# A change to a kernel

A Trainium2 kernel in raw Bass. Each change is traced through the code before it is run; then its result is given, and at the end why.

## The inputs

From the reference program:

~~~python
kernel_name = 'mk_adj_preln_d2_adj_r2_f3b90c'
~~~

The reference program's inputs, by name, type and shape:

~~~text
x: float32 [8192, 128]
adj: float32 [8192, 8192]
L0_gnn_weight: float32 [128, 128]
L0_gnn_att_weight: float32 [4, 64]
L1_gnn_W_msg: float32 [128, 128]
L1_gnn_b_msg: float32 [128]
L1_gnn_W_ih: float32 [384, 128]
L1_gnn_W_hh: float32 [384, 128]
L1_gnn_b_ih: float32 [384]
L1_gnn_b_hh: float32 [384]
~~~

## The kernel

This version passes the check below. Parts that the changes do not touch are left out, as marked.

~~~python
from contextlib import ExitStack
import numpy as np
import concourse.bass as bass
from concourse import mybir
F32 = mybir.dt.float32
BF16 = mybir.dt.bfloat16
I32 = mybir.dt.int32
ALU = mybir.AluOpType
ACT = mybir.ActivationFunctionType
AX = mybir.AxisListType
P = 128
N, D = 8192, 128
H = 4
F = D // H
T = N // P
G = 4
NG = T // G
ALPHA = 0.2
BIG = 9.0e15
EPS = 1e-5
SLOTS = 4
BITS = 14
IBITS = 10
WORDS = 592
HALF = WORDS // 2
LAST = N - (BITS - 1) * WORDS
CUT = (0, BITS // 2 * WORDS, N)
PIECE = CUT[1]
SEG = [(0, HALF // 2), (HALF // 2, HALF)]
CAND = 4 * 8
LEVELS = 3
K = 16
KR = K - 2
NEI0 = (127 + IBITS) * WORDS
W_DMAS = 4 + 2 * H
B_DMAS = 9
XC = 16
TW = D + H
assert WORDS <= 1 << IBITS and BITS + IBITS <= 24 and WORDS == 2 * HALF and 0 < LAST <= WORDS
def gat_gru_kernel(nc, x, adj, weight, att, W_msg, b_msg, W_ih, W_hh, b_ih, b_hh, out):
    ctx = ExitStack()
    with ctx:
        def sb(name, shape, dt=F32):
            return ctx.enter_context(nc.sbuf_tensor(name, shape, dt))
        def sem(name):
            return ctx.enter_context(nc.semaphore(name))
        wh_table = nc.dram_tensor("wh_table", [N, TW], F32, kind="Internal").ap()
        g_table = nc.dram_tensor("g_table", [N, D], F32, kind="Internal").ap()
# ... lines 49 to 57 left out
        nbr_val = sb("nbr_val", [P, T, 3])
# ... lines 59 to 64 left out
        pid = sb("pid", [P, 1])
        pid_i = sb("pid_i", [P, 1], I32)
        pid1 = sb("pid1", [P, 1])
        ident = sb("ident", [P, P])
# ... lines 69 to 78 left out
        whbar = sb("whbar", [P, D])
        adj_in = sb("adj_in", [P, SLOTS, PIECE])
        ind = sb("ind", [P, 2, N], BF16)
        cand = sb("cand", [P, G, CAND])
        cand_i = sb("cand_i", [P, G, CAND], I32)
        word_i = sb("word_i", [P, G, CAND], I32)
        bits_i = sb("bits_i", [P, G, CAND], I32)
        bits = sb("bits", [P, G, CAND])
        top = sb("top", [P, G, CAND])
        expo = sb("expo", [P, G, CAND], I32)
        taken = sb("taken", [P, G, LEVELS * CAND])
        taken2 = sb("taken2", [P, G, LEVELS * CAND])
        nbr = sb("nbr", [P, G, K])
        first2 = sb("first2", [P, G, 2])
        send = sb("send", [P, G, K])
        rest = sb("rest", [P, G])
        list_end = sb("list_end", [P, G])
        below = sb("below", [P, G, P])
        recv = sb("recv", [P, G, K])
        place = sb("place", [P, G])
        picked = sb("picked", [P, G, KR])
        edge_j = sb("edge_j", [P, G])
        idx = sb("idx", [P, G, 3], I32)
        row_f = sb("row_f", [P, G, 3])
        row_i = sb("row_i", [P, G, 3], I32)
        val_idx = sb("val_idx", [P, G, 3], I32)
        tile_row = sb("tile_row", [P, G])
        tile_low = sb("tile_low", [P, G])
        checks = sb("checks", [P, 4, NG])
        over = sb("over", [P, 10])
        over1 = sb("over1", [P, 1])
        empty = sb("empty", [P, 2 * T])
        over_f = sb("over_f", [1, 1])
        over_i = sb("over_i", [1, 1], I32)
        valid = sb("valid", [P, 2, G, K])
        valid3 = sb("valid3", [P, 2, G, 3])
        sel = sb("sel", [P, 2, G, KR])
        own = sb("own", [P, 2, G, P])
        ownT = sb("ownT", [P, 2, G, P])
        rows_in = sb("rows_in", [P, 2, G, 3, TW])
        vals_in = sb("vals_in", [P, 2, G, 3])
        mask = sb("mask", [P, G, 3])
        cm = sb("cm", [P, G, 3, H + 1])
        cm_rest = sb("cm_rest", [P, G, KR, H + 1])
        pen = sb("pen", [P, G, K])
        logit_c = sb("logit_c", [P, G, K, H])
        cmax = sb("cmax", [P, G, H])
        smax = sb("smax", [P, G, H])
# ... lines 127 to 150 left out
        nmr0 = sb("nmr0", [P, T])
        hsum = sb("hsum", [P, NG])
        hbar = sb("hbar", [P, 1])
        hbar_b = sb("hbar_b", [P, P])
        idx2 = sb("idx2", [P, 2, G, 3], I32)
        arena = adj_in[:, 0, :]
        def carve(k, n=1):
            return arena[:, k * G * D:(k + n) * G * D]
# ... lines 159 to 196 left out
        ps = ctx.enter_context(nc.psum_tensor("ps", [P, 8, 512], F32))
# ... lines 198 to 216 left out
        hT_done = sem("hT_done")
        wh_done = sem("wh_done")
        table_rows = sem("table_rows")
        table_out = [sem(f"table_out{i}") for i in range(2)]
        hbar_done = sem("hbar_done")
        whbar_mm = sem("whbar_mm")
        act_step = sem("act_step")
        dve_step = sem("dve_step")
        ind_done = sem("ind_done")
        pack_done = sem("pack_done")
        seg_done = sem("seg_done")
        rest_done = sem("rest_done")
        off_done = sem("off_done")
        own_done = sem("own_done")
        recv_mm = sem("recv_mm")
        recv_done = sem("recv_done")
        idx_done = sem("idx_done")
        gathered = [sem(f"gathered{i}") for i in range(2)]
        crest_done = sem("crest_done")
        c_mm = sem("c_mm")
        pm_done = sem("pm_done")
        pm_mm = sem("pm_mm")
        pm3_done = sem("pm3_done")
        lg_done = sem("lg_done")
        ex_done = sem("ex_done")
        weighted = sem("weighted")
        agg_mm = sem("agg_mm")
        var2_done = sem("var2_done")
        sd2_done = sem("sd2_done")
        ln2_done = sem("ln2_done")
        h2_done = sem("h2_done")
        h2tr_mm = sem("h2tr_mm")
        h2T_done = sem("h2T_done")
        g_mm = sem("g_mm")
        g_copied = sem("g_copied")
        g_out = [sem(f"g_out{i}") for i in range(2)]
        over_done = sem("over_done")
        over_mm = sem("over_mm")
        passed_pool = sem("passed_pool")
# ... lines 256 to 300 left out
        out_done = [sem(f"out_done{i}") for i in range(2)]
        def tiles(t0, n=G):
            return bass.ds(t0, n)
        def tile_of(a, t):
            return a[:, bass.ds(t, 1), :].rearrange("p o d -> p (o d)")
        def units(m):
            if 2 <= m < 2 * G:
                return (2 * m - 4, 2 * m - 3)
            if 2 * G <= m < 3 * G:
                return (m + G,)
            return ()
        def turn_bank(q):
            return 4 if q % 2 and q < 3 * G else 7
        def schedule(eng, body):
            body(0, 0, "c")
            body(1, 1, "ct")
            body(2, 0, "ctb")
            body(3, 1, "ctbg")
            with eng.Fori(2, NG // 2) as i:
                body(i * 2, 0, "ctbg")
                body(i * 2 + 1, 1, "ctbg")
            body(NG, 0, "tbg")
            body(NG + 1, 1, "bg")
            body(NG + 2, 0, "g")
        with nc.Block() as block:
            @block.sync
            def _(sp):
                def load(tile, half, slot):
                    a, b = CUT[half], CUT[half + 1]
                    sp.dma_start(adj_in[:, slot, 0:b - a], adj[bass.ds(tile * P, P), a:b]).then_inc(adj_sem[slot], 16)
                sp.wait_ge(const_done, 1)
                for h in range(H):
# ... lines 333 to 340 left out
                    load(n // 2, n % 2, n)
                with sp.Fori(0, T // 2 - 1) as i:
                    for n in range(SLOTS):
                        sp.wait_ge(ind_done, i * SLOTS + n + 1)
                        load(i * 2 + 2 + n // 2, n % 2, n)
            @block.gpsimd
            def _(pool):
                nc.gpsimd.iota(iota_i[:], [[1, WORDS]], base=0, channel_multiplier=0)
                nc.gpsimd.iota(pid_i[:], [[0, 1]], base=0, channel_multiplier=1).then_inc(iota_done, 1)
                def gather(par, s):
                    pool.wait_ge(idx_done, s + 1)
                    pool.sem_inc(passed_pool, 1)
                    for t in range(G):
                        for k in range(3):
                            nc.gpsimd.indirect_dma_start(
                                out=rows_in[:, par, t, k, :], out_offset=None, in_=wh_table,
                                in_offset=bass.IndirectOffsetOnAxis(ap=idx[:, t, k:k + 1], axis=0),
                            ).then_inc(gathered[par], 16)
                            nc.gpsimd.indirect_dma_start(
                                out=vals_in[:, par, t, k:k + 1], out_offset=None, in_=adj_values,
                                in_offset=bass.IndirectOffsetOnAxis(ap=val_idx[:, t, k:k + 1], axis=0),
                            ).then_inc(gathered[par], 16)
                def store(q, par):
                    pool.wait_ge(table_rows, q + 1)
                    pool.dma_start(wh_rows[:, tiles(q * G), :], t_buf[:, par]).then_inc(table_out[par], 16)
                with pool.Fori(0, NG // 2) as i:
                    store(i * 2, 0)
                    store(i * 2 + 1, 1)
                for par in range(2):
                    pool.wait_ge(table_out[par], 16 * (NG // 2))
                gather(0, 0)
                gather(1, 1)
                with pool.Fori(1, NG // 2) as i:
                    for par in range(2):
                        pool.wait_ge(agg_mm, i * 2 + par - 1)
                        gather(par, i * 2 + par)
            @block.scalar
            def _(act):
                act.dma_start(wx[:, 0:D], weight).then_inc(w_in, 16)
                act.dma_start(w_raw[:, 0, :], W_msg).then_inc(w_in, 16)
# ... lines 381 to 384 left out
                def deviation0(c):
                    act.wait_ge(var_done, c + 1)
                    nc.scalar.activation(sd0[:, c * XC:(c + 1) * XC], var0[:, c * XC:(c + 1) * XC], ACT.Sqrt, bias=epsc[:, 0:1]) \
                        .then_inc(sd_done, 1)
                def turned0(q):
                    act.wait_ge(htr_done, q + 1)
                    if q >= 2:
                        act.wait_ge(wh_done, q - 1)
                    nc.scalar.activation(hT[:, q % 2].rearrange("p g d -> p (g d)"), ps[:, turn_bank(q), :], ACT.Relu,
                                         accum_out=hsum[:, q:q + 1]).then_inc(hT_done, 1)
                def indicate(s, t, half):
                    tile = s * G + t
                    slot = (2 * t + half) % SLOTS
                    if not isinstance(tile, int) or tile >= 2:
                        act.wait_ge(pack_done, tile - 1)
                    act.wait_ge(adj_sem[slot], (s * 2 + (2 * t + half) // SLOTS + 1) * 16)
                    a, b = CUT[half], CUT[half + 1]
                    nc.scalar.activation(ind[:, t % 2, a:b], adj_in[:, slot, 0:b - a].bitcast(I32), ACT.Relu, bias=1.0, scale=-1.0,
                                         accum_out=empty[:, bass.ds(tile * 2 + half, 1)]).then_inc(ind_done, 1)
                def h2_rows(s):
                    act.wait_ge(ln2_done, s + 1)
                    for t in range(G):
                        ins = nc.scalar.activation(h2[:, t, :],
                                                   tile_of(x1, s * G + t),
                                                   ACT.Relu, bias=nmr1[:, tiles(s * G + t, 1)], scale=rs1[:, tiles(s * G + t, 1)])
                    ins.then_inc(h2_done, 1)
                def h2_columns(s):
                    act.wait_ge(h2tr_mm, s + 1)
                    nc.scalar.copy(hT[:, 0], ps_tr).then_inc(h2T_done, 1)
                def message_out(s, par):
                    act.wait_ge(g_mm, s + 1)
                    if not isinstance(s, int) or s >= 2:
                        act.wait_ge(g_out[par], (s - par) * 8)
                    nc.scalar.copy(g_buf[:, par, :, 0:D], ps_tr).then_inc(g_copied, 1)
                    act.wait_ge(g_copied, s + 1)
                    act.dma_start(g_rows[:, tiles(s * G), :], g_buf[:, par, :, 0:D]).then_inc(g_out[par], 16)
                def spread(s):
                    act.wait_ge(pm_done, s + 1)
                    nc.scalar.copy(pm3[:, :, 0, :], pm[:])
                    nc.scalar.copy(pm3[:, :, 1, :], pm[:])
                    act.wait_ge(pm_mm, s + 1)
                    nc.scalar.copy(pm3[:, :, 2, :], ps_pm).then_inc(pm3_done, 1)
                def received(s):
                    act.wait_ge(recv_mm, s + 1)
                    nc.scalar.copy(recv[:], ps_recv).then_inc(recv_done, 1)
                def exps(s):
                    act.wait_ge(lg_done, s + 1)
                    nc.scalar.activation(ex[:], lg[:], ACT.Exp).then_inc(ex_done, 1)
                def deviation(s):
                    act.wait_ge(var2_done, s + 1)
                    nc.scalar.activation(sd[:], mv[:, :, 1], ACT.Sqrt, bias=epsc[:, 0:1]).then_inc(sd2_done, 1)
                def body(s, par, do):
                    def scan(t, half):
                        indicate(s, t, half)
                        if isinstance(s, int) and s < 2:
                            m = s * 2 * G + 2 * t + half
                            if 2 + m < T // XC:
                                deviation0(2 + m)
                            for q in units(m):
                                turned0(q)
# ... lines 445 to 477 left out
            def _(pe):
# ... lines 479 to 487 left out
                def turn0(q):
                    pe.wait_ge(h_done, q + 1)
                    if q >= 1:
                        pe.wait_ge(hT_done, q if turn_bank(q - 1) == turn_bank(q) else q - 1)
                    for t in range(G):
                        ins = nc.tensor.transpose(ps[:, turn_bank(q), t * P:(t + 1) * P], h_buf[q % 2][:, t, :], ident[:])
                    ins.then_inc(htr_done, 1)
                def project(q):
                    pe.wait_ge(hT_done, q + 1)
                    if q >= 1:
                        pe.wait_ge(table_rows, q)
                    for t in range(G):
                        ins = nc.tensor.matmul(ps[:, 5 + t // 2, (t % 2) * (TW + H):(t % 2 + 1) * (TW + H)], hT[:, q % 2, t, :], wx[:],
                                               start=True, stop=True)
                    ins.then_inc(wh_done, 1)
                def mean_row():
                    pe.wait_ge(hbar_done, 1)
                    pe.wait_ge(table_rows, NG)
                    nc.tensor.matmul(ps[:, 5, 0:D], hbar_b[:], wx[:, 0:D], start=True, stop=True).then_inc(whbar_mm, 1)
                def pack(s, t):
# ... lines 508 to 531 left out
                def rest_logits(s, par, busy):
                    pe.wait_ge(crest_done, s + 1)
                    if busy:
                        pe.wait_ge(recv_done, s + 2)
                    for t in range(G):
                        ins = nc.tensor.matmul(ps_c[:, t].rearrange("p k c -> p (k c)"), ownT[:, par, t, :],
                                               cm_rest[:, t].rearrange("p k c -> p (k c)"), start=True, stop=True)
                    ins.then_inc(c_mm, 1)
                def list_places(s, busy):
                    pe.wait_ge(rest_done, s + 1)
                    if busy:
                        pe.wait_ge(pm3_done, s - 1)
                    nc.tensor.matmul(ps_off, tri[:], rest[:], start=True, stop=True).then_inc(off_done, 1)
                def maxima(s, par):
                    pe.wait_ge(pm_done, s + 1)
                    for t in range(G):
                        ins = nc.tensor.matmul(ps_pm[:, t, :], own[:, par, t, :], pm[:, t, :], start=True, stop=True)
                    ins.then_inc(pm_mm, 1)
                def send_lists(s, par):
                    pe.wait_ge(own_done, s + 1)
                    for t in range(G):
                        ins = nc.tensor.matmul(ps_recv[:, t, :], own[:, par, t, :], send[:, t, :], start=True, stop=True)
                    ins.then_inc(recv_mm, 1)
                def aggregate(s, par):
                    pe.wait_ge(weighted, s + 1)
                    for t in range(G):
                        o = ps[:, 5 + t // 2, (t % 2) * TW:(t % 2 + 1) * TW]
                        nc.tensor.matmul(o, ident[:], rows_in[:, par, t, 0, :], start=True, stop=False)
                        nc.tensor.matmul(o, ident[:], rows_in[:, par, t, 1, :], start=False, stop=False)
                        ins = nc.tensor.matmul(o, ownT[:, par, t, :], rows_in[:, par, t, 2, :], start=False, stop=True)
                    ins.then_inc(agg_mm, 1)
                def message_columns(s):
                    pe.wait_ge(h2_done, s + 1)
                    if not isinstance(s, int) or s >= 1:
                        pe.wait_ge(g_copied, s)
                    for t in range(G):
                        ins = nc.tensor.transpose(ps_tr[:, t, :], h2[:, t, :], ident[:])
                    ins.then_inc(h2tr_mm, 1)
                def message_rows(s):
                    pe.wait_ge(h2T_done, s + 1)
                    for t in range(G):
                        ins = nc.tensor.matmul(ps_tr[:, t, :], hT[:, 0, t, :], wT[:, 0, :], start=True, stop=True)
                    ins.then_inc(g_mm, 1)
# ... lines 575 to 596 left out
                schedule(pe, body)
                pe.wait_ge(over_done, 1)
                nc.tensor.transpose(ps[0:1, 0, 0:P], over1[:], ident[:]).then_inc(over_mm, 1)
            @block.vector
            def _(dve):
                V = nc.vector
                steps = [0]
                def link(ins):
                    steps[0] += 1
                    ins.then_inc(dve_step, 1)
                    dve.wait_ge(dve_step, steps[0])
                def restart():
                    dve.sem_clear(dve_step)
                    steps[0] = 0
# ... lines 611 to 644 left out
                def bias_rows():
                    dve.wait_ge(b_in, B_DMAS * 16)
                    V.tensor_tensor(b_all[:, 0:2 * D], b_raw[:, 0:2 * D], b_raw[:, 3 * D:5 * D], ALU.add)
                    V.tensor_copy(b_all[:, 2 * D:3 * D], b_raw[:, 2 * D:3 * D])
                    link(V.tensor_copy(b_all[:, 3 * D:4 * D], b_raw[:, 5 * D:6 * D]))
                    link(V.tensor_copy(b_hi[:], b_all[:]))
                    link(V.tensor_copy(b_rows[:], b_hi[:]))
                    link(V.tensor_tensor(b_part[:], b_all[:], b_hi[:], ALU.subtract))
                    link(V.tensor_copy(b_lo[:], b_part[:]))
                    link(V.tensor_copy(b_rows[32:64, :], b_lo[32:64, :]))
                    link(V.tensor_tensor(b_part[:], b_part[:], b_lo[:], ALU.subtract))
                    link(V.tensor_copy(b_rows[64:96, :], b_part[64:96, :]))
                def columns_of(a, c):
                    return a[:, c * XC:(c + 1) * XC]
                def variance0(c):
                    dve.wait_ge(x_in[c], 16)
                    for t in range(c * XC, (c + 1) * XC):
                        ins = V.bn_stats(st0[:, t, :], x1[:, t, :])
                    link(ins)
                    st = st0[:, c * XC:(c + 1) * XC, :]
                    mean, half, var = columns_of(mean0, c), columns_of(half0, c), columns_of(var0, c)
                    V.tensor_tensor(half, st[:, :, 1], st[:, :, 4], ALU.subtract)
                    V.tensor_tensor(mean, st[:, :, 1], st[:, :, 4], ALU.add)
                    link(V.tensor_tensor(var, st[:, :, 2], st[:, :, 5], ALU.add))
                    link(V.scalar_tensor_tensor(out=half, in0=half, scalar=0.25, in1=half, op0=ALU.mult, op1=ALU.mult))
                    V.scalar_tensor_tensor(out=var, in0=var, scalar=1.0 / D, in1=half, op0=ALU.mult, op1=ALU.add).then_inc(var_done, 1)
                def norm0(c):
                    dve.wait_ge(sd_done, c + 1)
                    link(V.reciprocal(columns_of(rs0, c), columns_of(sd0, c)))
                    link(V.scalar_tensor_tensor(out=columns_of(nmr0, c), in0=columns_of(mean0, c), scalar=-0.5, in1=columns_of(rs0, c),
                                                op0=ALU.mult, op1=ALU.mult))
                def rows0(q):
                    if q >= 2:
                        dve.wait_ge(htr_done, q - 1)
                    for t in range(G):
                        n = q * G + t
                        ins = V.tensor_scalar(h_buf[q % 2][:, t, :], x1[:, n, :], rs0[:, n:n + 1], nmr0[:, n:n + 1], ALU.mult, ALU.add)
                    ins.then_inc(h_done, 1)
                def table(q):
                    dve.wait_ge(wh_done, q + 1)
                    if q >= 2:
                        dve.wait_ge(table_out[q % 2], (q // 2) * 16)
                    v = ps[:, 5:7, 0:2 * (TW + H)].rearrange("p b (t c) -> p b t c", t=2)
                    V.tensor_copy(parent[:, tiles(q * G), :].rearrange("p (b t) h -> p b t h", b=2), v[:, :, :, TW:TW + H])
                    V.tensor_copy(child[:, tiles(q * G), :].rearrange("p (b t) h -> p b t h", b=2), v[:, :, :, D:TW])
                    V.tensor_copy(t_buf[:, q % 2].rearrange("p (b t) c -> p b t c", b=2), v[:, :, :, 0:TW]) \
                        .then_inc(table_rows, 1)
                def mean_row():
                    dve.wait_ge(hT_done, NG)
                    link(V.tensor_reduce(hbar[:], hsum[:], AX.X, ALU.add))
                    V.tensor_scalar(hbar_b[:], hbar_b[:], hbar[:, 0:1], None, ALU.mult).then_inc(hbar_done, 1)
# ... lines 696 to 713 left out
                def woven(m):
                    for q in units(m):
                        table(q)
                    for q in units(m + 1):
                        if q >= 2:
                            rows0(q)
                    if m == 3 * G - 1:
                        mean_row()
                    if m == 3 * G + 1:
                        bias_rows()
                        dve.wait_ge(whbar_mm, 1)
                        link(V.tensor_copy(whbar[:], ps[:, 5, 0:D]))
                def search(s, t):
                    dve.wait_ge(pack_done, s * G + t + 1)
                    dve.sem_inc(passed_dve, 1)
                    for j in range(4):
                        a, b = SEG[j % 2]
                        ins = V.max(cand[:, t, j * 8:(j + 1) * 8], ps[:, (t % 2) * 2 + j // 2, a:b])
                    ins.then_inc(seg_done, 1)
                def decode(s):
                    dve.wait_ge(seg_done, s * G + G)
                    link(V.tensor_scalar(cand_i[:], cand[:], 0.0, None, ALU.max))
                    V.tensor_scalar(word_i[:], cand_i[:], (1 << IBITS) - 1, None, ALU.bitwise_and)
                    link(V.tensor_scalar(bits_i[:], cand_i[:], ((1 << BITS) - 1) << IBITS, None, ALU.bitwise_and))
                    link(V.tensor_copy(bits[:], bits_i[:]))
                    for n in range(LEVELS):
                        V.tensor_scalar(top[:].bitcast(I32), bits[:].bitcast(I32), 0x7F800000, None, ALU.bitwise_and)
                        link(V.tensor_scalar(expo[:], bits[:].bitcast(I32), 23, None, ALU.logical_shift_right))
                        V.scalar_tensor_tensor(out=taken[:, :, n * CAND:(n + 1) * CAND], in0=expo[:], scalar=float(WORDS),
                                               in1=word_i[:], op0=ALU.mult, op1=ALU.add)
                        link(V.tensor_tensor(bits[:], bits[:], top[:], ALU.subtract))
                    V.tensor_reduce(checks[:, 0, bass.ds(s, 1)], bits[:].rearrange("p g c -> p (g c)"), AX.X, ALU.max)
                    link(V.tensor_reduce(checks[:, 1, bass.ds(s, 1)], cand[:].rearrange("p g (s e) -> p (g s) e", e=8)[:, :, 7],
                                         AX.X, ALU.max))
                def list_neighbours(s, par):
# ... lines 749 to 754 left out
                    for t in range(G):
                        ins = V.max(nbr[:, t, 8:16], taken2[:, t, :])
                    link(ins)
                    V.tensor_scalar(valid[:, par], nbr[:], float(NEI0), None, ALU.is_ge)
                    V.tensor_scalar(send[:, :, 0:KR], nbr[:, :, 2:K], float(NEI0), 0.0, ALU.subtract, ALU.max)
                    link(V.tensor_scalar(first2[:], nbr[:, :, 0:2], float(NEI0), 0.0, ALU.subtract, ALU.max))
                    V.tensor_reduce(checks[:, 2, bass.ds(s, 1)], nbr[:, :, K - 1], AX.X, ALU.max)
                    V.tensor_reduce(rest[:], valid[:, par, :, 2:K], AX.X, ALU.add).then_inc(rest_done, 1)
                def list_edges(s, par):
                    dve.wait_ge(off_done, s + 1)
                    link(V.tensor_copy(send[:, :, KR], ps_off))
                    link(V.tensor_tensor(list_end[:], rest[:], send[:, :, KR], ALU.add))
                    V.tensor_reduce(checks[:, 3, bass.ds(s, 1)], list_end[:], AX.X, ALU.max)
                    for t in range(G):
                        V.tensor_scalar(below[:, t, :], iota[:], send[:, t, KR:KR + 1], None, ALU.is_lt)
                    link(V.memset(place[:], 0.0))
                    for t in range(G):
                        ins = V.scalar_tensor_tensor(out=own[:, par, t, :], in0=iota[:], scalar=list_end[:, t:t + 1],
                                                     in1=below[:, t, :], op0=ALU.is_lt, op1=ALU.subtract)
                    ins.then_inc(own_done, 1)
                def edge_indices(s, par):
                    dve.wait_ge(recv_done, s + 1)
                    V.tensor_scalar(valid3[:, par, :, 2], recv[:, :, K - 1], 0.0, None, ALU.is_gt)
                    V.tensor_copy(valid3[:, par, :, 0:2], valid[:, par, :, 0:2])
                    link(V.tensor_scalar(place[:], recv[:, :, KR], -1.0, pid[:, 0:1], ALU.mult, ALU.add))
                    link(V.tensor_tensor(sel[:, par], iota[:, 0:KR].unsqueeze(1).to_broadcast([P, G, KR]),
                                         place[:].unsqueeze(2).to_broadcast([P, G, KR]), ALU.is_equal))
                    link(V.tensor_tensor(picked[:], sel[:, par], recv[:, :, 0:KR], ALU.mult))
                    V.tensor_copy(idx[:, :, 0:2], first2[:])
                    V.tensor_copy(row_f[:, :, 0], tile_row[:])
                    V.tensor_copy(row_f[:, :, 1], tile_row[:])
                    link(V.tensor_reduce(edge_j[:], picked[:], AX.X, ALU.add))
                    V.tensor_copy(idx[:, :, 2], edge_j[:])
                    V.tensor_copy(edge_row[:, tiles(s * G)], recv[:, :, K - 1])
                    link(V.tensor_tensor(row_f[:, :, 2], recv[:, :, K - 1], tile_low[:], ALU.add))
                    link(V.tensor_scalar(row_f[:, :, 2], row_f[:, :, 2], 0.0, None, ALU.max))
                    V.tensor_copy(nbr_idx[:, tiles(s * G), :], idx[:])
                    V.tensor_scalar(tile_row[:], tile_row[:], float(G * P), None, ALU.add)
                    V.tensor_scalar(tile_low[:], tile_low[:], float(G * P), None, ALU.add)
                    link(V.tensor_copy(row_i[:], row_f[:]))
                    link(V.tensor_scalar(row_i[:], row_i[:], int(np.log2(N)), None, ALU.logical_shift_left))
                    V.tensor_tensor(val_idx[:], row_i[:], idx[:], ALU.bitwise_or).then_inc(idx_done, 1)
                    for t in range(G):
                        ins = V.tensor_scalar(ownT[:, par, t, :], iota1[:], recv[:, t, K - 1:K], None, ALU.is_equal)
                    link(ins)
                def child_logits(s, par):
                    dve.wait_ge(gathered[par], (s - par) * (3 * G * 2 * 8) + 3 * G * 2 * 16)
                    link(V.tensor_tensor(nbr_val[:, tiles(s * G), :], vals_in[:, par], valid3[:, par], ALU.mult))
                    link(V.tensor_scalar(mask[:], nbr_val[:, tiles(s * G), :], 0.0, None, ALU.is_gt))
                    V.tensor_tensor(cm[:, :, :, 0:H], rows_in[:, par, :, :, D:TW],
                                    mask[:].unsqueeze(3).to_broadcast([P, G, 3, H]), ALU.mult)
                    link(V.tensor_copy(cm[:, :, :, H], mask[:]))
                    V.tensor_tensor(cm_rest[:], sel[:, par].unsqueeze(3).to_broadcast([P, G, KR, H + 1]),
                                    cm[:, :, 2, :].unsqueeze(2).to_broadcast([P, G, KR, H + 1]), ALU.mult) \
                        .then_inc(crest_done, 1)
                def row_maximum(s, par):
                    dve.wait_ge(c_mm, s + 1)
                    V.tensor_scalar(pen[:, :, 0:2], mask[:, :, 0:2], -1.0, BIG, ALU.add, ALU.mult)
                    link(V.tensor_scalar(pen[:, :, 2:K], ps_c[:, :, :, H], -1.0, BIG, ALU.add, ALU.mult))
                    V.tensor_tensor(logit_c[:, :, 0:2, :], cm[:, :, 0:2, 0:H],
                                    pen[:, :, 0:2].unsqueeze(3).to_broadcast([P, G, 2, H]), ALU.add)
                    link(V.tensor_tensor(logit_c[:, :, 2:K, :], ps_c[:, :, :, 0:H],
                                         pen[:, :, 2:K].unsqueeze(3).to_broadcast([P, G, KR, H]), ALU.add))
                    V.tensor_copy(pm[:, :, 0:H], parent[:, tiles(s * G), :])
                    link(V.tensor_reduce(cmax[:], logit_c[:].rearrange("p g k h -> p g h k"), AX.X, ALU.max))
                    link(V.tensor_tensor(smax[:], cmax[:], pm[:, :, 0:H], ALU.add))
                    V.scalar_tensor_tensor(out=pm[:, :, H:2 * H], in0=smax[:], scalar=ALPHA, in1=smax[:],
                                           op0=ALU.mult, op1=ALU.max).then_inc(pm_done, 1)
                def edge_logits(s, par):
                    dve.wait_ge(pm3_done, s + 1)
                    lgv = lg[:].rearrange("p (g k) h -> p g k h", g=G)
                    link(V.tensor_tensor(lgv, rows_in[:, par, :, :, D:TW], pm3[:, :, :, 0:H], ALU.add))
                    link(V.scalar_tensor_tensor(out=lg2[:], in0=lg[:], scalar=ALPHA, in1=lg[:], op0=ALU.mult, op1=ALU.max))
                    link(V.tensor_tensor(lgv, lg2[:].rearrange("p (g k) h -> p g k h", g=G), pm3[:, :, :, H:2 * H], ALU.subtract))
                    V.tensor_scalar(lg[:], lg[:], 0.0, None, ALU.min).then_inc(lg_done, 1)
                def weigh(s, par):
                    dve.wait_ge(ex_done, s + 1)
                    r = rows_in[:, par].rearrange("p g k c -> p (g k) c")
                    link(V.tensor_tensor(r[:, :, D:TW], ex[:],
                                         mask[:].rearrange("p g k -> p (g k)").unsqueeze(2).to_broadcast([P, 3 * G, H]), ALU.mult))
                    rf = r[:, :, 0:D].rearrange("p e (h f) -> p e h f", h=H)
                    V.tensor_tensor(rf, rf, r[:, :, D:TW].unsqueeze(3).to_broadcast([P, 3 * G, H, F]), ALU.mult) \
                        .then_inc(weighted, 1)
                def add_first(s):
                    dve.wait_ge(agg_mm, s + 1)
                    agg = ps[:, 5:7, 0:2 * TW].rearrange("p b (t c) -> p b t c", t=2)
                    link(V.tensor_scalar(zsafe[:].rearrange("p (b t) h -> p b t h", b=2), agg[:, :, :, D:TW], 0.5, None, ALU.max))
                    V.tensor_scalar(none[:].rearrange("p (b t) -> p b t", b=2), agg[:, :, :, D], 0.5, None, ALU.is_lt)
                    link(V.reciprocal(rz[:], zsafe[:]))
                    for b in range(2):
                        V.tensor_tensor(attn[:, 2 * b:2 * b + 2, :].rearrange("p t (h f) -> p t h f", h=H),
                                        agg[:, b, :, 0:D].rearrange("p t (h f) -> p t h f", h=H),
                                        rz[:, 2 * b:2 * b + 2, :].unsqueeze(3).to_broadcast([P, 2, H, F]), ALU.mult)
                    for t in range(G):
                        ins = V.scalar_tensor_tensor(out=xb[:, t, :], in0=whbar[:], scalar=none[:, t:t + 1], in1=tile_of(x1, s * G + t),
                                                     op0=ALU.mult, op1=ALU.add)
                    link(ins)
                    link(V.tensor_tensor(attn[:], attn[:], xb[:], ALU.add))
                    V.tensor_copy(x1[:, tiles(s * G), :], attn[:])
                    for t in range(G):
                        ins = V.bn_stats(stats[:, t, :], attn[:, t, :])
                    link(ins)
                    for t in range(G):
                        ins = V.bn_aggr(mv[:, t, :], stats[:, t, :])
                    ins.then_inc(var2_done, 1)
                def finish_norm(s):
                    dve.wait_ge(sd2_done, s + 1)
                    link(V.reciprocal(rs1[:, tiles(s * G)], sd[:]))
                    V.scalar_tensor_tensor(out=nmr1[:, tiles(s * G)], in0=mv[:, :, 0], scalar=-1.0, in1=rs1[:, tiles(s * G)], op0=ALU.mult, op1=ALU.mult) \
                        .then_inc(ln2_done, 1)
                def body(s, par, do):
                    early = isinstance(s, int) and s < 2
                    if "g" in do:
                        weigh(s - 3, 1 - par)
                    if "t" in do:
                        search(s - 1, 3)
                        decode(s - 1)
                    if "g" in do:
                        add_first(s - 3)
                    if early:
                        woven(s * 2 * G)
                        woven(s * 2 * G + 1)
                    if "c" in do:
                        search(s, 0)
                    if "t" in do:
                        list_neighbours(s - 1, 1 - par)
                    if "g" in do:
                        finish_norm(s - 3)
                    if early:
                        woven(s * 2 * G + 2)
                        woven(s * 2 * G + 3)
                    if "t" in do:
                        list_edges(s - 1, 1 - par)
                    if "c" in do:
                        search(s, 1)
                    if "b" in do:
                        child_logits(s - 2, par)
                    if early:
                        woven(s * 2 * G + 4)
                        woven(s * 2 * G + 5)
                    if "t" in do:
                        edge_indices(s - 1, 1 - par)
                    if "b" in do:
                        row_maximum(s - 2, par)
                    if "c" in do:
                        search(s, 2)
                    if early:
                        woven(s * 2 * G + 6)
                        woven(s * 2 * G + 7)
                    if "b" in do:
                        edge_logits(s - 2, par)
                    if steps[0]:
                        restart()
                schedule(dve, body)
                V.tensor_reduce(over[:, 4:5], empty[:], AX.X, ALU.max)
                link(V.tensor_reduce(over[:, 0:4], checks[:], AX.X, ALU.max))
                for n, bound in enumerate((0.5, float(1 << IBITS), float(NEI0), P + 0.5, PIECE + 0.5)):
                    ins = V.tensor_scalar(over[:, 5 + n:6 + n], over[:, n:n + 1], bound, None, ALU.is_ge)
                link(ins)
                V.tensor_reduce(over1[:], over[:, 5:10], AX.X, ALU.max).then_inc(over_done, 1)
                dve.wait_ge(over_mm, 1)
                link(V.tensor_reduce(over_f[:], ps[0:1, 0, 0:P], AX.X, ALU.max))
                link(V.tensor_copy(over_i[:], over_f[:]))
                restart()
        with nc.Block() as block:
            @block.sync
            def _(sp):
                general = sp.value_load(over_i[0:1, 0:1], min_val=0, max_val=1)
                with sp.If(general > 0):
                    sp.dma_start(all_rows, wh_rows[:, :, 0:D]).then_inc(gen_all, 16)
                    with sp.Fori(0, T) as i:
                        sp.wait_ge(gen_tile, i + 1)
                        sp.dma_start(adj_row, adj[bass.ds(i * P, P), :]).then_inc(gen_in, 16)
                        sp.dma_start(gen_x, x[bass.ds(i * P, P), :]).then_inc(gen_in, 16)
                    sp.wait_ge(gen_tile, T + 1)
                    sp.dma_start(all_rows, g_rows).then_inc(gen_all, 16)
                    with sp.Fori(0, T) as i:
                        sp.wait_ge(gen_tile, i + (T + 1))
                        sp.dma_start(adj_row, adj[bass.ds(i * P, P), :]).then_inc(gen_in, 16)
                        sp.wait_ge(gen_final, i + 1)
                        sp.dma_start(out[bass.ds(i * P, P), :], gen_out).then_inc(gen_stored, 16)
                    sp.wait_ge(gen_stored, 16 * T)
                with sp.Else():
                    with sp.Fori(0, NG // 2) as i:
                        for par in range(2):
                            sp.wait_ge(fin_done, i * 2 + par + 1)
                            sp.dma_start(out_rows[:, tiles((i * 2 + par) * G), :], fin[:, par]).then_inc(out_done[par], 16)
                    for par in range(2):
                        sp.wait_ge(out_done[par], 16 * (NG // 2))
            @block.gpsimd
            def _(pool):
# ... lines 946 to 948 left out
                with pool.Else():
                    def gather(q, par):
                        pool.wait_ge(idx2_done, q + 1)
                        pool.sem_inc(passed_pool, 1)
                        for t in range(G):
                            for k in range(3):
                                nc.gpsimd.indirect_dma_start(
                                    out=rows_in[:, par, t, k, 0:D], out_offset=None, in_=g_table,
                                    in_offset=bass.IndirectOffsetOnAxis(ap=idx2[:, par, t, k:k + 1], axis=0),
                                ).then_inc(gathered2[par], 16)
                    for par in range(2):
                        pool.wait_ge(g_out[par], 16 * (NG // 2))
                    gather(0, 0)
                    gather(1, 1)
# ... lines 963 to 967 left out
            def _(dve):
                V = nc.vector
                steps = [0]
                def link(ins):
                    steps[0] += 1
                    ins.then_inc(dve_step, 1)
                    dve.wait_ge(dve_step, steps[0])
                def restart():
                    dve.sem_clear(dve_step)
                    steps[0] = 0
                def column(a, i):
                    return a[:, bass.ds(i, 1), :].rearrange("p o h -> p (o h)")
                def stage(b):
                    V.tensor_copy(gen_block, adj_row[:, bass.ds(b * P, P)]).then_inc(block_done, 1)
                general = dve.value_load(over_i[0:1, 0:1], min_val=0, max_val=1)
                with dve.If(general > 0):
                    dve.sem_inc(gen_tile, 1)
                    dve.sem_inc(gen_store_free, 1)
                    with dve.Fori(0, T) as i:
# ... lines 987 to 991 left out
                        with dve.Fori(0, T) as b:
# ... lines 993 to 1000 left out
                            restart()
                        V.memset(over[:], 0.0).then_inc(max_step, 1)
                        dve.wait_ge(max_mm, i + 1)
                        link(V.tensor_reduce(cmax[:, 0, :], ps[:, 1, :].rearrange("p (h j) -> p h j", h=H), AX.X, ALU.max))
# ... lines 1005 to 1008 left out
                        link(V.tensor_scalar(gen_cols, pm[:, 0, :].unsqueeze(2).to_broadcast([P, 2 * H, P]), 1.0, None, ALU.mult))
                        V.memset(over[:], 0.0).then_inc(cols_done, 1)
                        dve.wait_ge(cols_mm, i + 1)
                        link(V.tensor_copy(gen_pm[:, 0:H, :], ps[:, 2, :].rearrange("p (k i) -> p k i", k=H)))
# ... lines 1013 to 1045 left out
                    with dve.Fori(0, T) as i:
# ... lines 1047 to 1057 left out
                        link(V.memset(over[:], 0.0))
                        V.memset(over[:], 0.0).then_inc(gen_sum, 1)
                        dve.wait_ge(gen_rz_done, i + 1)
                        link(V.scalar_tensor_tensor(out=gen_u, in0=gen_rz[:, 0:D], scalar=1.0, in1=ps[:, 5, 3 * D:4 * D], op0=ALU.add, op1=ALU.mult))
# ... lines 1062 to 1074 left out
                with dve.Else():
                    def indices(q, par):
                        V.tensor_copy(idx2[:, par], nbr_idx[:, tiles(q * G), :]).then_inc(idx2_done, 1)
                    def prepare(q, par):
                        dve.wait_ge(gathered2[par], (q - par) * (3 * G * 8) + 3 * G * 16)
                        for t in range(G):
                            V.tensor_scalar(ownT[:, par, t, :], iota1[:], edge_row[:, tiles(q * G + t, 1)], None, ALU.is_equal)
                        r = rows_in[:, par].rearrange("p g k c -> p (g k) c")[:, :, 0:D]
                        V.tensor_tensor(r, r, nbr_val[:, tiles(q * G), :].rearrange("p g k -> p (g k)").unsqueeze(2)
                                        .to_broadcast([P, 3 * G, D]), ALU.mult).then_inc(weighted2, 1)
                    def gates(q, par):
                        i_n, h_n = ps[:, 0:G, 2 * D:3 * D], ps[:, 0:G, 3 * D:4 * D]
                        dve.wait_ge(rz_done, q + 1)
                        V.scalar_tensor_tensor(out=rh[:], in0=rzt[:, :, 0:D], scalar=1.0, in1=h_n, op0=ALU.add, op1=ALU.mult) \
                            .then_inc(dve_step, 1)
                        dve.wait_ge(dve_step, q * 4 + 1)
                        V.scalar_tensor_tensor(out=rh[:], in0=rh[:], scalar=0.5, in1=i_n, op0=ALU.mult, op1=ALU.add) \
                            .then_inc(rh_done, 1)
                    def finish(q, par):
                        dve.wait_ge(n_done, q + 1)
                        V.tensor_tensor(rh[:], h2r[:, par], nt[:], ALU.subtract).then_inc(dve_step, 1)
                        V.tensor_tensor(nt[:], nt[:], x1[:, tiles(q * G), :], ALU.add)
                        dve.wait_ge(dve_step, q * 4 + 2)
# ... lines 1098 to 1108 left out
                    def body(q, par, more, idx_more):
                        if idx_more:
                            indices(q + 2, par)
                        if more:
                            prepare(q + 1, 1 - par)
                        gates(q, par)
                        finish(q, par)
# ... lines 1116 to 1123 left out
            def _(act):
                general = act.value_load(over_i[0:1, 0:1], min_val=0, max_val=1)
                with act.If(general > 0):
                    with act.Fori(0, T) as i:
# ... lines 1128 to 1139 left out
                        act.wait_ge(gen_g_done, i + 1)
                        act.dma_start(g_table[bass.ds(i * P, P), :], gen_msg).then_inc(gen_g_out, 16)
                        act.wait_ge(gen_g_out, i * 16 + 16)
                        act.sem_inc(gen_tile, 1)
# ... lines 1144 to 1157 left out
                    def normed(q, par):
                        if not isinstance(q, int) or q >= 2:
                            act.wait_ge(fin_done, q - 1)
                        for t in range(G):
                            ins = nc.scalar.activation(h2r[:, par, t, :], tile_of(x1, q * G + t), ACT.Relu,
                                                       bias=nmr1[:, tiles(q * G + t, 1)], scale=rs1[:, tiles(q * G + t, 1)])
                        ins.then_inc(h2r_done, 1)
# ... lines 1165 to 1188 left out
                def turn(n):
                    pe.wait_ge(block_done, n + 1)
                    nc.tensor.transpose(ps[:, 0, 0:P], gen_block, ident[:]).then_inc(turned, 1)
# ... lines 1192 to 1271 left out
_INS = ['x', 'adj', 'L0_gnn_weight', 'L0_gnn_att_weight', 'L1_gnn_W_msg', 'L1_gnn_b_msg', 'L1_gnn_W_ih', 'L1_gnn_W_hh',
        'L1_gnn_b_ih', 'L1_gnn_b_hh']
def kernel(**inputs):
# ... lines 1275 to 1280 left out
    for name in _INS:
        a = _np.ascontiguousarray(inputs[name])
        arrays[f"in_{name}"] = a
        args[name] = nc.dram_tensor(f"in_{name}", a.shape, _mybir.dt.from_np(a.dtype), kind="ExternalInput").ap()
    out = nc.dram_tensor("out_0", (N, D), F32, kind="ExternalOutput").ap()
# ... lines 1286 to 1291 left out
~~~

## The check

Each version is built for the chip and then run in the instruction-level simulator with its race detector on. The run must end, and the outputs must be finite and agree with the reference within bounds. A version can fail by a data race, a semaphore race, a deadlock, NaN or inf, wrong values, a read of memory that it has not written, or a refusal by the build. The simulator fills memory that was never written with NaN and refuses most reads of bytes that still belong to an earlier tile.

## Change 1, to the kernel above

~~~diff
--- before.py
+++ after.py
@@ -101,11 +101,12 @@
         idx = sb("idx", [P, G, 3], I32)
         row_f = sb("row_f", [P, G, 3])
         row_i = sb("row_i", [P, G, 3], I32)
-        val_idx = sb("val_idx", [P, G, 3], I32)
+        val_idx = sb("val_idx", [P, 2, G, 3], I32)
         tile_row = sb("tile_row", [P, G])
         tile_low = sb("tile_low", [P, G])
-        checks = sb("checks", [P, 4, NG])
-        over = sb("over", [P, 10])
+        checks = sb("checks", [P, 5, NG])
+        over = sb("over", [P, 12])
+        unsure = sb("unsure", [P, G, 3])
         over1 = sb("over1", [P, 1])
         empty = sb("empty", [P, 2 * T])
         over_f = sb("over_f", [1, 1])
@@ -232,6 +233,7 @@
         recv_done = sem("recv_done")
         idx_done = sem("idx_done")
         gathered = [sem(f"gathered{i}") for i in range(2)]
+        values_in = [sem(f"values_in{i}") for i in range(2)]
         crest_done = sem("crest_done")
         c_mm = sem("c_mm")
         pm_done = sem("pm_done")
@@ -356,10 +358,12 @@
                                 out=rows_in[:, par, t, k, :], out_offset=None, in_=wh_table,
                                 in_offset=bass.IndirectOffsetOnAxis(ap=idx[:, t, k:k + 1], axis=0),
                             ).then_inc(gathered[par], 16)
+                    for t in range(G):
+                        for k in range(3):
                             nc.gpsimd.indirect_dma_start(
                                 out=vals_in[:, par, t, k:k + 1], out_offset=None, in_=adj_values,
-                                in_offset=bass.IndirectOffsetOnAxis(ap=val_idx[:, t, k:k + 1], axis=0),
-                            ).then_inc(gathered[par], 16)
+                                in_offset=bass.IndirectOffsetOnAxis(ap=val_idx[:, par, t, k:k + 1], axis=0),
+                            ).then_inc(values_in[par], 16)
                 def store(q, par):
                     pool.wait_ge(table_rows, q + 1)
                     pool.dma_start(wh_rows[:, tiles(q * G), :], t_buf[:, par]).then_inc(table_out[par], 16)
@@ -793,14 +797,13 @@
                     V.tensor_scalar(tile_low[:], tile_low[:], float(G * P), None, ALU.add)
                     link(V.tensor_copy(row_i[:], row_f[:]))
                     link(V.tensor_scalar(row_i[:], row_i[:], int(np.log2(N)), None, ALU.logical_shift_left))
-                    V.tensor_tensor(val_idx[:], row_i[:], idx[:], ALU.bitwise_or).then_inc(idx_done, 1)
+                    V.tensor_tensor(val_idx[:, par], row_i[:], idx[:], ALU.bitwise_or).then_inc(idx_done, 1)
                     for t in range(G):
                         ins = V.tensor_scalar(ownT[:, par, t, :], iota1[:], recv[:, t, K - 1:K], None, ALU.is_equal)
                     link(ins)
                 def child_logits(s, par):
-                    dve.wait_ge(gathered[par], (s - par) * (3 * G * 2 * 8) + 3 * G * 2 * 16)
-                    link(V.tensor_tensor(nbr_val[:, tiles(s * G), :], vals_in[:, par], valid3[:, par], ALU.mult))
-                    link(V.tensor_scalar(mask[:], nbr_val[:, tiles(s * G), :], 0.0, None, ALU.is_gt))
+                    dve.wait_ge(gathered[par], (s - par) * (3 * G * 8) + 3 * G * 16)
+                    link(V.tensor_copy(mask[:], valid3[:, par]))
                     V.tensor_tensor(cm[:, :, :, 0:H], rows_in[:, par, :, :, D:TW],
                                     mask[:].unsqueeze(3).to_broadcast([P, G, 3, H]), ALU.mult)
                     link(V.tensor_copy(cm[:, :, :, H], mask[:]))
@@ -857,6 +860,13 @@
                     for t in range(G):
                         ins = V.bn_aggr(mv[:, t, :], stats[:, t, :])
                     ins.then_inc(var2_done, 1)
+                def keep_values(s, par):
+                    dve.wait_ge(values_in[par], (s - par) * (3 * G * 8) + 3 * G * 16)
+                    val = nbr_val[:, tiles(s * G), :]
+                    link(V.tensor_tensor(val, vals_in[:, par], valid3[:, par], ALU.mult))
+                    link(V.tensor_scalar(unsure[:], val, 0.0, None, ALU.is_gt))
+                    link(V.tensor_tensor(unsure[:], valid3[:, par], unsure[:], ALU.subtract))
+                    V.tensor_reduce(checks[:, 4, bass.ds(s, 1)], unsure[:].rearrange("p g k -> p (g k)"), AX.X, ALU.max)
                 def finish_norm(s):
                     dve.wait_ge(sd2_done, s + 1)
                     link(V.reciprocal(rs1[:, tiles(s * G)], sd[:]))
@@ -871,6 +881,7 @@
                         decode(s - 1)
                     if "g" in do:
                         add_first(s - 3)
+                        keep_values(s - 3, 1 - par)
                     if early:
                         woven(s * 2 * G)
                         woven(s * 2 * G + 1)
@@ -906,12 +917,12 @@
                     if steps[0]:
                         restart()
                 schedule(dve, body)
-                V.tensor_reduce(over[:, 4:5], empty[:], AX.X, ALU.max)
-                link(V.tensor_reduce(over[:, 0:4], checks[:], AX.X, ALU.max))
-                for n, bound in enumerate((0.5, float(1 << IBITS), float(NEI0), P + 0.5, PIECE + 0.5)):
-                    ins = V.tensor_scalar(over[:, 5 + n:6 + n], over[:, n:n + 1], bound, None, ALU.is_ge)
+                V.tensor_reduce(over[:, 5:6], empty[:], AX.X, ALU.max)
+                link(V.tensor_reduce(over[:, 0:5], checks[:], AX.X, ALU.max))
+                for n, bound in enumerate((0.5, float(1 << IBITS), float(NEI0), P + 0.5, 0.5, PIECE + 0.5)):
+                    ins = V.tensor_scalar(over[:, 6 + n:7 + n], over[:, n:n + 1], bound, None, ALU.is_ge)
                 link(ins)
-                V.tensor_reduce(over1[:], over[:, 5:10], AX.X, ALU.max).then_inc(over_done, 1)
+                V.tensor_reduce(over1[:], over[:, 6:12], AX.X, ALU.max).then_inc(over_done, 1)
                 dve.wait_ge(over_mm, 1)
                 link(V.tensor_reduce(over_f[:], ps[0:1, 0, 0:P], AX.X, ALU.max))
                 link(V.tensor_copy(over_i[:], over_f[:]))
~~~

### Trace

1. The diff in order.
   - `val_idx` becomes `[P, 2, G, 3]`, `checks` `[P, 5, NG]`, `over` `[P, 12]`, and `unsure` is new. The growth is about 170 bytes a partition, so no space sum is needed.
   - Two semaphores `values_in[0..1]` are added.
   - Pool `gather` issues 12 row DMAs on `gathered[par]`, then 12 value DMAs on `values_in[par]` from `val_idx[:, par]`.
   - `edge_indices` writes `val_idx[:, par]`.
   - `child_logits` waits only on rows, builds `mask` from `valid3[:, par]`, and no longer writes `nbr_val`.
   - `keep_values` is new. It writes `nbr_val`, `unsure` and `checks[:, 4, s]`, and is called as `keep_values(s - 3, 1 - par)` after `add_first`.
   - The tail reduction is renumbered to six bounds.

2. Semaphore counts. Each gather posts 3·G = 12 DMAs of 16, which is 192, on each of the two semaphores. The waits are `(s - par) * (3 * G * 8) + 3 * G * 16`. For s=0, par=0: 0+192=192. For s=1, par=1: 192. For s=2: 2·96+192=384. For s=8: 768+192=960, the fifth gather of parity 0. For s=15, par=1: 14·96+192=1536, which is 8·192. Both semaphores match, and the parity of s-3 in body s is indeed `1 - par`.

3. Coverage of `keep_values`. Body 3 is the first with "g" and keeps s=0. The loop has i from 2 to 7, bodies 4..15, keeping 1..12. Bodies 16, 17 and 18 keep 13, 14 and 15. All 16 groups of `nbr_val` and all 16 columns of `checks[:, 4]` are written once, before the tail reduce and before the second block reads `nbr_val`.

4. Can gather s+2 overwrite `vals_in[:, par]` while `keep_values(s)` reads it? Pool waits `agg_mm` at s+1 for that gather, and `keep_values(s)` comes after `add_first(s)`, which waits for the same value. That wait therefore does not protect the read. The other wait in `gather` is `pool.wait_ge(idx_done, s + 1)`, which for gather s+2 means `idx_done` ≥ s+3. That increment sits on the `val_idx` write of `edge_indices(s+2)`, run in body s+3. Within body s+3, "g" calls `keep_values(s)` before "t" calls `edge_indices(s+2)`. Numbers: gather 2 needs `idx_done` ≥ 3, raised in body 3 after `keep_values(0)`; gather 15 needs 16, raised in body 16 after `keep_values(13)`. The read of `vals_in` carries a `link`, so it has completed before the increment. The line `V.tensor_tensor(val_idx[:, par], ...).then_inc(idx_done, 1)` closes the question.

5. Can those increments of `values_in[par]` mix with an open wait? Gather s+2 starts only after the increment of step 4, and that follows DVE's own wait on the full count for gather s. The Trainium skill's DMA page warns that two DMAs in flight sharing a semaphore make an intermediate count meaningless. Here each wait asks for all 12 DMAs outstanding on that semaphore, and the next 12 are held back. The same holds for `gathered[par]`, whose wait in `child_logits(s)` is in body s+2, ahead of body s+3. No semaphore race follows.

6. Index buffers. `idx` is still single. Body s runs `child_logits(s-2)`, which waits for every row DMA of gather s-2, before `edge_indices(s-1)` rewrites `idx`. Only row DMAs read `idx`. The value DMAs of gather s-2 may still be in flight then, reading `val_idx` of parity s-2, while `edge_indices(s-1)` writes the other parity. The same half is rewritten by `edge_indices(s)` in body s+1, after `keep_values(s-2)` in that same body has waited for those value DMAs. Bodies 1 and 2 write halves 0 and 1 for the first time; body 3 rewrites half 0 after `keep_values(0)`. Without the second half this would be a race; with it the order holds.

7. `valid3` lifetime. `edge_indices(s)` writes `valid3[:, par]` in body s+1. Readers are `child_logits(s)` in body s+2 and `keep_values(s)` in body s+3. The next writer of that parity is `edge_indices(s+2)` in body s+3, after `keep_values(s)`, whose last read of `valid3` is linked. The write in body s+1 is followed by several links.

8. `mask` lifetime. `weigh(s-3)` opens body s and reads `mask`; `child_logits(s-2)` later writes it, with links of `add_first` and `finish_norm` between. The new `link(V.tensor_copy(mask[:], valid3[:, par]))` precedes both readers `cm` and `cm[..., H]`. With `nbr_val` gone from `child_logits`, does any first-block consumer read it early? None is printed; its printed reader is `prepare` in the second block.

9. Does the mask keep its value? `valid3` is 1 where a list slot holds a neighbour and 0 elsewhere. `indicate` computes relu(1 - int bits), giving 1 for a zero and 0 for a positive float. Negative entries give a large sum in `empty` and set the fallback flag. The exact use of `ind` in `pack` is left out, as is part of `list_neighbours`. A listed neighbour has a positive value, so value·valid > 0 equals valid. If it did not, `checks[:, 4]` would reach 1 and raise the fallback.

10. Hazards inside `keep_values`. `val` is written and linked, then read; `unsure` is written and linked, updated in place elementwise and linked, then reduced. The final reduce of body s reads `unsure` without a link, but `finish_norm` in the same body links a later DVE instruction, and the next body's write is far beyond. In body 18 `finish_norm(15)` also links after the last `checks` write. `restart()` then clears `dve_step` after every link has been waited for. All operands are fp32 SBUF and DVE has at most two tensor inputs, all starting at partition 0.

11. Tail. `checks` is `[P, 5, 16]`, reduced over X to `over[:, 0:5]`; `empty` goes to column 5. The bounds n=0..5 are 0.5, 1024, NEI0, P+0.5, 0.5, PIECE+0.5, which pair with columns 0..5. Outputs go to `over[:, 6:12]`, exactly the width. Both reduces precede a link. The flag reduction reads `6:12`.

12. Deadlock. In body s, `keep_values(s-3)` needs gather s-3. That gather needs `idx_done` ≥ s-2 (body s-2) and `agg_mm` ≥ s-4, both earlier. In body 18 gather 15 needs `idx_done` 16 (body 16) and `agg_mm` ≥ 14, aggregate 13, which depends on `weigh(13)` of body 16. No cycle forms. Parts of PE's and ACT's bodies are left out, but the diff adds no wait to them.

13. Second block. `rows_in` is refilled by new gathers after both blocks' boundary. The last row DMAs were waited for in `child_logits(15)` and the last value DMAs in `keep_values(15)`, so no gather is in flight.

14. Weighing. The riskiest new access is the late read of `vals_in[:, par]`, since `agg_mm` alone no longer guards it; the `idx_done` increment after `keep_values` in body order closes it. The doubled `val_idx` covers value DMAs that outlive the row wait. No fault was found; the remaining doubt lies in left-out lines. The forecast is a pass.

Verdict before the run: it passes the check (chance of passing: 91 in 100).

### Result

The version passed the check. It also gave the right result on a Trainium2 chip.

## Why change 1 passed

A near version failed with a data race:

~~~text
RaceCondition: Single-core race (core 0)
WRITE(val_idx) without proper synchronization with prior op READ(val_idx) that updates values_in0 to 16, but this WRITE only waited on values_in0 >= 0.
Prior Instruction I-200 :  PL DMACopy out=[dt.float32@vals_in_set:[[24, 128], [1, 1]]] in=[dt.float32@in_adj_set:[[1, 67108864], [1, 1]], dt.int32@val_idx_set:[[12, 128], [1, 1]], R[Pool_last_index_198]] queue=qPoolDynamic mode=Copy oob_is_err=True cce_op=AluOpType.bypass single_packet=False ant_dge_precooked=False  update:S[values_in0]+=16
[cut]
~~~

From that version to this one:

~~~diff
--- before.py
+++ after.py
@@ -102,5 +102,5 @@
         row_f = sb("row_f", [P, G, 3])
         row_i = sb("row_i", [P, G, 3], I32)
-        val_idx = sb("val_idx", [P, G, 3], I32)
+        val_idx = sb("val_idx", [P, 2, G, 3], I32)
         tile_row = sb("tile_row", [P, G])
         tile_low = sb("tile_low", [P, G])
@@ -363,5 +363,5 @@
                             nc.gpsimd.indirect_dma_start(
                                 out=vals_in[:, par, t, k:k + 1], out_offset=None, in_=adj_values,
-                                in_offset=bass.IndirectOffsetOnAxis(ap=val_idx[:, t, k:k + 1], axis=0),
+                                in_offset=bass.IndirectOffsetOnAxis(ap=val_idx[:, par, t, k:k + 1], axis=0),
                             ).then_inc(values_in[par], 16)
                 def store(q, par):
@@ -798,5 +798,5 @@
                     link(V.tensor_copy(row_i[:], row_f[:]))
                     link(V.tensor_scalar(row_i[:], row_i[:], int(np.log2(N)), None, ALU.logical_shift_left))
-                    V.tensor_tensor(val_idx[:], row_i[:], idx[:], ALU.bitwise_or).then_inc(idx_done, 1)
+                    V.tensor_tensor(val_idx[:, par], row_i[:], idx[:], ALU.bitwise_or).then_inc(idx_done, 1)
                     for t in range(G):
                         ins = V.tensor_scalar(ownT[:, par, t, :], iota1[:], recv[:, t, K - 1:K], None, ALU.is_equal)
~~~

The change lets value DMAs outlive the wait in `child_logits`, which now covers only `gathered[par]`. Before the change, that one wait also covered the value DMAs. It stood ahead of the next `edge_indices` and so protected a single `val_idx`. Now the first wait on `values_in[par]` is in `keep_values(s - 3, 1 - par)`. `edge_indices(1)` runs in body 2, while `keep_values(0)` runs only in body 3.

The near version kept one `val_idx`. Its message names exactly this: a write of `val_idx` against the offset read of I-200, which raises `values_in0` to 16, while the writer had waited only for `values_in0 >= 0`. The message does not print the writer; it is likely the `V.tensor_tensor(val_idx[:], ...)` of `edge_indices(1)`.

With `V.tensor_tensor(val_idx[:, par], ...)` that write goes to half 1. Half 0 is rewritten in body 3, after `dve.wait_ge(values_in[par], ...)` has asked for 192 = 12 · 16, all of gather 0. `vals_in` is kept by the same order: gather 2 needs `idx_done` 3, raised after `keep_values(0)` has read it.

The deciding rule agrees in the message, the code and the Trainium skill's DMA page: a DMA's full completion count shows that it is done, an intermediate count does not. An index buffer may be rewritten once that count has been waited for.

The trace in hindsight. The forecast was right. Step 6 decided it: it found that without the second half there would be a race, which the near version's run shows. Step 4 rightly closed `vals_in` by `idx_done`, not `agg_mm`.

False in step 6: "Only row DMAs read `idx`". DVE reads it too, in the `nbr_idx` copy and in the `val_idx` OR; the row DMAs are the only DMAs that do.

False in step 8: "both readers `cm` and `cm[..., H]`". `mask` has four printed readers: those two, `pen` in `row_maximum`, and `weigh`. All follow the linked copy. Step 8 also names `prepare` as the printed reader of `nbr_val`; `keep_values` reads it too, through `val`, after the linked write.

Steps 9 and 12 leaned on left-out parts of `pack`, `list_neighbours` and the PE and ACT bodies. The pass settles those doubts for the tested inputs; the fallback through `checks[:, 4]` is not run as far as is shown.

To carry over. When a completion wait is split and one part is moved later, list every buffer the delayed DMAs still read, index tensors included. Check that each rewrite comes after the new wait or goes to another half.
